# A change to a kernel

A Trainium2 kernel in raw Bass. Each change is traced through the code before it is run; then its result is given, and at the end why.

## The inputs

From the reference program:

~~~python
kernel_name = 'mk_flamingo_gated_d4_seqx_r8_63cf46'
~~~

The reference program's inputs, by name, type and shape:

~~~text
x: float32 [4, 256, 128]
ctx_1024: float32 [4, 1601, 128]
ctxb_2048x8: float32 [4, 1601, 8]
mask_1x1xSxS2_bk1: bool [1, 1, 256, 1601]
g_xattn: float32 [4]
g_ffn: float32 [4]
L0_xattn_Wq: float32 [128, 128]
L0_xattn_bq: float32 [128]
L0_xattn_Wk: float32 [128, 128]
L0_xattn_bk: float32 [128]
L0_xattn_Wv: float32 [128, 128]
L0_xattn_bv: float32 [128]
L0_xattn_Wo: float32 [128, 128]
L0_xattn_bo: float32 [128]
L0_ffn_W_fc: float32 [512, 128]
L0_ffn_ln_w: float32 [512]
L0_ffn_ln_b: float32 [512]
L0_ffn_W_proj: float32 [128, 512]
L1_xattn_q_w: float32 [128, 128]
L1_xattn_q_b: float32 [128]
L1_xattn_k_w: float32 [128, 128]
L1_xattn_k_b: float32 [128]
L1_xattn_v_w: float32 [128, 128]
L1_xattn_v_b: float32 [128]
L1_xattn_kg_w: float32 [128, 128]
L1_xattn_kg_b: float32 [128]
L1_xattn_vg_w: float32 [128, 128]
L1_xattn_vg_b: float32 [128]
L1_xattn_out_w: float32 [128, 128]
L1_xattn_out_b: float32 [128]
L1_xattn_gate: float32 []
L1_ffn_Wr: float32 [128, 8]
L1_ffn_W1: float32 [8, 128, 512]
L1_ffn_b1: float32 [8, 512]
L1_ffn_W2: float32 [8, 512, 128]
L1_ffn_b2: float32 [8, 128]
L2_xattn_wq: float32 [128, 128]
L2_xattn_wk: float32 [128, 128]
L2_xattn_wv: float32 [128, 128]
L2_xattn_wo: float32 [128, 128]
L2_ffn_w_freq_real: float32 [128, 128]
L2_ffn_w_freq_imag: float32 [128, 128]
L2_ffn_bias: float32 [128]
L3_xattn_Wq: float32 [128, 128]
L3_xattn_Wk: float32 [128, 128]
L3_xattn_Wv: float32 [128, 128]
L3_xattn_Wo: float32 [128, 128]
L3_ffn_gate_w: float32 [128, 8]
L3_ffn_gate_b: float32 [8]
L3_ffn_w1: float32 [8, 128, 256]
L3_ffn_b1: float32 [8, 256]
L3_ffn_w2: float32 [8, 256, 128]
L3_ffn_b2: float32 [8, 128]
~~~

## The kernel

This version passes the check below. Parts that the changes do not touch are left out, as marked.

~~~python
from contextlib import ExitStack
import concourse.bass as bass
from concourse import mybir
F32 = mybir.dt.float32
F16 = mybir.dt.float16
U8 = mybir.dt.uint8
ALU = mybir.AluOpType
ACT = mybir.ActivationFunctionType
AX = mybir.AxisListType
P = 128
B, S, D = 4, 256, 128
H, DH = 16, 8
S2 = 1601
TOK = B * S
LAYERS = 4
NT = TOK // P
QT = S // P
HG = 4
UNITS = B * H // HG
PAUSE = 2
PAIRS = HG // 2
R = 32
# ... lines 23 to 31 left out
FULL = S2 // P
TAIL = S2 - FULL * P
KT = FULL + 1
LKT = S // P
VW = D
E1, HID0, HID1, HID3 = 8, 512, 512, 256
def chunk_cols(nk):
    if nk == S2:
        w = S2 // 4
        return [(0, w + 1), (w, w + 1), (2 * w + 1, w), (3 * w + 1, w)]
    return [(0, nk)]
def ring(n, size):
    banks = [f % size for f in range(n)]
    if banks[-1] == banks[0]:
        banks[-1] = banks[-3]
    return banks
class Run:
    def __init__(self, index, layer, nk, mask, before):
# ... lines 50 to 56 stand in the diff
        self.kt = (nk + P - 1) // P
        self.fills = PAIRS * self.kt
        self.c = QT * PAIRS * len(self.chunks)
        self.uses = self.c + 1
        self.banks = ring(2 * self.fills, 3)
        self.u0 = before.u0 + UNITS if before else 0
        self.use0 = before.use0 + UNITS * before.uses if before else 0
        self.fill0 = before.fill0 + UNITS * before.fills if before else 0
        self.step0 = before.step0 + UNITS * before.kt if before else 0
    def step(self, j):
        n = len(self.chunks)
        if self.mask:
            qt, c, i = j // (2 * HG), j // HG % 2, (0, 2, 1, 3)[j % HG]
# ... lines 70 to 75 stand in the diff
        return next(d for d in range(1, 9) if self.banks[f - d] == self.banks[f])
    def use(self, n, k, first=False):
        return self.use0 + (k - (k > self.turn) if first else n * self.uses - 1 + k)
    def slot(self, par, k, first=False):
        return (k - (k > self.turn) if first else par + 1 + k) % 2
    def pieces(self, first=False):
        return [(k, None if k == self.turn else k - (k > self.turn)) for k in range(self.uses) if not (first and k == self.turn)]
def runs():
    out = []
    for layer, nk, mask in ((0, S2, False), (1, S, False), (1, S2, False), (2, S2, False), (3, S2, True)):
        out.append(Run(len(out), layer, nk, mask, out[-1] if out else None))
    return out
RUNS = runs()
LOCAL = 1
IN_DMAS = 16 * (1 + HG) // 2
FREE_SCORE, FREE_EXP, FREE_PT, FREE_PV = 2, 5, 2, 1
FREE_UP, FREE_HID, FREE_ACC, FREE_W = 4, 3, 8, 4
ROUTE_V = [(3, 12, 0), (15, 24, 12)]
SQUARE = [("L0_xattn_Wq", 0), ("L0_xattn_Wk", 0), ("L0_xattn_Wv", 0), ("L0_xattn_Wo", 0),
# ... lines 95 to 97 left out
          ("L3_xattn_Wq", 1), ("L3_xattn_Wk", 1), ("L3_xattn_Wv", 1), ("L3_xattn_Wo", 1)]
SQ = {n: i for i, (n, _) in enumerate(SQUARE)}
# ... lines 100 to 114 left out
NROW = _at
# ... lines 116 to 123 left out
def flamingo(nc, a, out):
    ctx = ExitStack()
    with ctx:
        def sb(name, shape, dt=F32):
            return ctx.enter_context(nc.sbuf_tensor(name, shape, dt))
        def sem(name):
            return ctx.enter_context(nc.semaphore(name))
# ... lines 131 to 135 left out
        wsq = sb("wsq", [P, len(SQUARE), D])
        ident = sb("ident", [P, P])
        ident16 = sb("ident16", [P, P], F16)
        mask_eye = sb("mask_eye", [P, P], F16)
        ones = sb("ones", [P, P])
        rows = sb("rows", [1, NROW])
# ... lines 142 to 144 left out
        ctxT = sb("ctxT", [P, 2, S2])
        k1c = sb("k1c", [P, 2, S2 + 1], F16)
        k2c = sb("k2c", [P, 2, S2 + 1], F16)
        v_all = sb("v_all", [P, B, KT, VW])
        v_loc = sb("v_loc", [P, B, LKT, VW])
        gate = sb("gate", [P, B, KT])
        gate_e = sb("gate_e", [P, B, KT])
        qf = sb("qf", [P, TOK])
        q1c = sb("q1c", [P, TOK], F16)
        q2c = sb("q2c", [P, TOK], F16)
        kp1 = [sb(f"kp1_{i}", [P, S2 + 1], F16) for i in range(2)]
        kp2 = [sb(f"kp2_{i}", [P, S2 + 1], F16) for i in range(2)]
        qp1 = [sb(f"qp1_{i}", [P, HG, S], F16) for i in range(2)]
        qp2 = [sb(f"qp2_{i}", [P, HG, S], F16) for i in range(2)]
        vg = [sb(f"vg_{i}", [P, KT, HG, R]) for i in range(2)]
        early_mem = [sb(f"early_{i}", [P, 2, HG, S]) for i in range(2)]
        pt = [m[:, 0, :, :] for m in early_mem]
        mx = [sb(f"mx_{i}", [P, QT * HG, 4]) for i in range(2)]
# ... lines 163 to 169 stand in the diff
        on_loc = sb("on_loc", [P, NT, D])
        rec = sb("rec", [P, NT, H])
        rec0 = sb("rec0", [P, NT, H])
# ... lines 173 to 207 left out
        early = early_mem[1][:, :, :, :].rearrange("p a b q -> p (a b q)")
        tern = early[:, 0:2 * HID0].rearrange("p (k d) -> p k d", k=2)
        tern_neg = early[:, 2 * HID0:4 * HID0].rearrange("p (k d) -> p k d", k=2)
# ... lines 211 to 216 stand in the diff
            "p (b k d) -> p b k d", b=2, d=D)
        mask8 = kp1[1][:, 0:S2].bitcast(U8).rearrange("p (t n) -> p t n", t=QT)
        wfc_raw = kp1[0][:, 0:2 * HID0].bitcast(F32).rearrange("p (c d) -> p c d", d=D)
        wpr_raw = kp2[0][:, 0:2 * HID0].bitcast(F32)
        gate_in = kp2[1][:, 0:2 * B * KT * 8].bitcast(F32).rearrange("p (b k c) -> p b k c", b=B, k=KT)
        above, tied = [k2c[:, i, 0:2 * NT * E1 * E1].bitcast(F32).rearrange("p (t e j) -> p t e j", t=NT, e=E1)
                       for i in range(2)]
        lk1, lk2 = [xn[:, 4 * i:4 * i + 4, :].rearrange("p t d -> p (t d)").bitcast(F16) for i in range(2)]
        free16 = v_all[:, :, :, :].rearrange("p b k d -> p (b k d)").bitcast(F16)
# ... lines 226 to 232 left out
        acc = on
        ytmp = on_loc
        pa = [ctx.enter_context(nc.psum_tensor(f"score_ring_{i}", [P, 2, 512], F32)) for i in range(2)]
        pe_ = [ctx.enter_context(nc.psum_tensor(f"exp_ring_{i}", [P, 512], F32)) for i in range(3)]
        po = ctx.enter_context(nc.psum_tensor("pv_bank", [P, 512], F32))
        PB = [pa[0][:, 0, :], pa[0][:, 1, :], pa[1][:, 0, :], pa[1][:, 1, :],
              pe_[0][:, :], pe_[1][:, :], pe_[2][:, :], po[:, :]]
        ctxT_d = dram("ctxT_d", [B, P, S2], F32)
        k_d = [dram(f"k_d{r.index}", [UNITS, P, r.nk], F16) for r in RUNS]
        q_d = [dram(f"q_d{l}", [UNITS, P, S], F16) for l in range(4)]
        ld_x, ld_w, ld_wt, ld_cols, ld_rows, ld_mask, ld_gate, ld_misc, ld_fc = [
            sem(n) for n in ("ld_x", "ld_w", "ld_wt", "ld_cols", "ld_rows", "ld_mask", "ld_gate", "ld_misc", "ld_fc")]
        consts = sem("consts")
        dconst = sem("dconst")
        padded0, padded = sem("padded0"), sem("padded")
        w_turned, w_kept = sem("w_turned"), sem("w_kept")
        prep_v = sem("prep_v")
        prep_a = sem("prep_a")
        prep_p = sem("prep_p")
        ctx_t, ctx_e = sem("ctx_t"), sem("ctx_e")
        prep_w, prep_p0, f_ve, f_rs, r_acc = [sem(n) for n in ("prep_w", "prep_p0", "f_ve", "f_rs", "r_acc")]
        ctx_in, ctx_out, c_ld, k_out, in1, in2, m_in, e_w = [
            [sem(f"{n}_{i}") for i in range(2)] for n in ("ctx_in", "ctx_out", "c_ld", "k_out", "in1", "in2", "m_in", "e_w")]
        ln_st, ln_mv, ln_ve, ln_rs, ln_xn, ln_t, ln_xt = [
            sem(n) for n in ("ln_st", "ln_mv", "ln_ve", "ln_rs", "ln_xn", "ln_t", "ln_xt")]
        q_ps, q_f, q_1, q_2, q_out, q_out2 = [sem(n) for n in ("q_ps", "q_f", "q_1", "q_2", "q_out", "q_out2")]
        k_ps, v_ps, k_1, k_2, v_ok = [sem(n) for n in ("k_ps", "v_ps", "k_1", "k_2", "v_ok")]
# ... lines 260 to 265 stand in the diff
            sem(n) for n in ("o_t", "o_rec", "o_inv", "o_n", "o_add", "on_t", "on_e", "y_ps", "y_t", "x_ok")]
        f_up, f_act, f_st0, f_st, f_n, f_t, f_ht, f_dn, f_x = [
            sem(n) for n in ("f_up", "f_act", "f_st0", "f_st", "f_n", "f_t", "f_ht", "f_dn", "f_x")]
# ... lines 269 to 275 stand in the diff
        row = lambda name, n: spread[:, ROW[name or "zero"]:ROW[name or "zero"] + n]
        def ln_at(layer, ffn):
            return 2 * layer + ffn
        @block.sync
        def _(sp):
            sp.dma_start(x[:, :, :], a["x"].rearrange("b (t p) d -> p (b t) d", p=P)).then_inc(ld_x, 16)
            def ctx_load(b):
                if b >= 2:
                    sp.wait_ge(ctx_t, 4 * (b - 1))
                sp.dma_start(ctx_raw[:, b % 2, 0:FULL, :],
                             a["ctx_1024"][b, 0:FULL * P, :].rearrange("(t p) d -> p t d", p=P)
                             ).then_inc(ctx_in[b % 2], 16)
                sp.dma_start(ctx_raw[0:TAIL, b % 2, FULL, :], a["ctx_1024"][b, FULL * P:S2, :]
                             ).then_inc(ctx_in[b % 2], 16)
            ctx_load(0)
            sp.wait_ge(dconst, 3)
# ... lines 292 to 298 left out
            for name, k in ROWS:
                if name != "zero":
                    src = a[name]
                    src = src.rearrange("(a n) -> a n", a=1) if len(src.shape) == 1 else src
                    sp.dma_start(rows[0:1, ROW[name]:ROW[name] + k], src).then_inc(ld_rows, 16)
            ctx_load(1)
            for b in range(B):
                sp.dma_start(gate_in[:, b, 0:FULL, :],
                             a["ctxb_2048x8"][b, 0:FULL * P, :].rearrange("(t p) c -> p t c", p=P)
                             ).then_inc(ld_gate, 16)
                sp.dma_start(gate_in[0:TAIL, b, FULL, :], a["ctxb_2048x8"][b, FULL * P:S2, :]).then_inc(ld_gate, 16)
# ... lines 310 to 317 left out
            def split_rows(dst, b, part):
                v = dst[4 * b:4 * b + 4].rearrange("g (i r) n -> (g i) r n", r=R)
                return v[:, DH * part:DH * part + DH, :]
            def constant_rows(r):
                for b in range(B):
                    sp.dma_start(k_d[r.index][4 * b:4 * b + 4].rearrange("g (i r) n -> (g i) r n", r=R)[:, KQ:R, :],
                                 one16[:, 0:r.nk]).then_inc(padded0, 16)
            def k_prep(r):
                g = r.ctx
                if r.layer == 0:
                    sp.wait_ge(dconst, 4)
                    constant_rows(r)
                    ctx_load(2)
                else:
                    for i in range(2):
                        sp.wait_ge(ctx_out[i], 16 * B // 2)
# ... lines 334 to 339 stand in the diff
                        sp.dma_start(ctxT_d[b], ctxT[:, b % 2, :]).then_inc(ctx_out[b % 2], 16)
                        if b == 0:
                            ctx_load(3)
                    elif b + 2 < B:
                        c_load(r, g, b + 2)
                    k_store(r, g, b)
                    if b == 1:
                        sp.wait_ge(q_out, 16 * (12 + 8 * r.layer))
                        if r.layer:
                            sp.wait_ge(q_out2, 16 * 4 * r.layer)
                        if r.layer == 0:
# ... lines 351 to 357 stand in the diff
                        else:
                            sp.wait_ge(k_out[0], 48 * (B // 2 * g + 1))
                        loads_start(RUNS[LOCAL] if r.layer == 1 else r)
# ... lines 361 to 365 left out
            def k_store(r, g, b):
                n = B * g + b
                sp.wait_ge(k_1, 4 * (n + 1))
                for part in (0, 2):
                    sp.dma_start(split_rows(k_d[r.index], b, part), k1c[:, b % 2, 0:S2]).then_inc(k_out[b % 2], 16)
                sp.wait_ge(k_2, 4 * (n + 1))
                sp.dma_start(split_rows(k_d[r.index], b, 1), k2c[:, b % 2, 0:S2]).then_inc(k_out[b % 2], 16)
            def q_store(l):
                sp.wait_ge(q_2, 2 * (l + 1))
                for b in range(B):
                    for part, src in ((0, q1c), (1, q1c), (2, q2c))[:2 if l else 3]:
                        sp.dma_start(split_rows(q_d[l], b, part), src[:, b * S:b * S + S]).then_inc(q_out, 16)
            def pass1(r, n, par):
                sp.dma_start(kp1[par][:, 0:r.nk], k_d[r.index][n]).then_inc(in1[par], 16)
                for i in range(HG):
                    sp.dma_start(qp1[par][R * i:R * i + KQ, i, :], q_d[r.layer][n, R * i:R * i + KQ, :]
                                 ).then_inc(in1[par], 16)
            def pass2(r, n, par):
                sp.dma_start(kp2[par][:, 0:r.nk], k_d[r.index][n]).then_inc(in2[par], 16)
                for i in range(HG):
                    sp.dma_start(qp2[par][R * i:R * i + KQ, i, :], q_d[r.layer][n, R * i:R * i + KQ, :]
                                 ).then_inc(in2[par], 16)
            def loads_start(r):
                pass1(r, 0, 0)
                pass1(r, 1, 1)
                if r.u0:
                    sp.wait_ge(fill, r.fill0)
                pass2(r, 0, 0)
            def loads(r):
                def maxima(n, par):
                    for h in range(PAIRS):
                        lo = 2 * R * h + KQ
                        sp.dma_start(qp2[par][lo:lo + 1, 2 * h:2 * h + 2, :], ms[par][2 * h:2 * h + 2, :]
                                     ).then_inc(m_in[par], 16)
                def unit(n, par, p1=True, p2=True, first=False):
                    sp.wait_ge(m_ok, r.u0 + n + 1)
                    sp.sem_inc(passed_sp, 1)
                    if p1:
                        pass1(r, n + 2, par)
                    sp.wait_ge(score_free, FREE_SCORE + (r.use(n + 1, r.turn) if p2 else
                                                         r.use0 + UNITS * r.uses - 1) + 1)
                    maxima(n, par)
                    if p2:
                        if not first:
                            sp.wait_ge(fill, r.fill0 + n * r.fills)
# ... lines 411 to 443 left out
            sp.dma_start(out.rearrange("b (t p) d -> p (b t) d", p=P), x[:, :, :]).then_inc(stored, 16)
            sp.wait_ge(stored, 16)
        @block.gpsimd
        def _(pool):
            pool.memset(ident[:, :], 0.0).then_inc(consts, 1)
            pool.memset(ident16[:, :], 0.0).then_inc(consts, 1)
            pool.memset(mask_eye[:, :], 0.0).then_inc(consts, 1)
# ... lines 451 to 466 left out
            def norm(s):
                for m in range(2):
                    half = slice(4 * m, 4 * m + 4)
                    pool.wait_ge(ln_mv, NT * s + 4 * m + 4)
                    pool.tensor_scalar(var_eps[:, half], mv[:, half, 1], LN_EPS, None, ALU.add).then_inc(ln_ve, 1)
                    pool.wait_ge(ln_ve, 2 * s + m + 1)
                    pool.tensor_tensor(rstd[:, half], var_eps[:, half], minus_half[:, half], ALU.pow).then_inc(ln_rs, 1)
            def local_store():
                pool.wait_ge(lk_2, 2)
                for b in range(B):
                    rows_ = k_d[LOCAL][4 * b:4 * b + 4].rearrange("g (i r) n -> (g i) r n", r=R)
# ... lines 478 to 480 left out
            def expert_bias(which, hid, bcol):
                cc = hid // P
                biases = cols[:, COL[bcol]:COL[bcol] + E1 * cc].rearrange("p (e c) -> p e c", c=cc)
                with pool.Fori(0, E1 // 2) as t:
                    for k in range(2):
# ... lines 486 to 488 left out
                        pool.sem_inc(passed_p, 1)
# ... lines 490 to 518 left out
            for l in range(LAYERS):
                norm(ln_at(l, 0))
                if l:
                    pool.wait_ge(q_2, 2 * (l + 1))
                    for b in range(B):
                        pool.dma_start(
                            q_d[l][4 * b:4 * b + 4].rearrange("g (i r) n -> (g i) r n", r=R)[:, 2 * DH:3 * DH, :],
                            q2c[:, b * S:b * S + S]).then_inc(q_out2, 16)
                if l == 1:
                    local_store()
                if l == 0:
                    weights([w for w in enumerate(SQUARE) if w[1][1]])
                    pool.wait_ge(dconst, 4)
# ... lines 532 to 536 left out
                    pool.wait_ge(prep_v, 3)
# ... lines 538 to 540 left out
                if l == 1:
                    pool.wait_ge(o_n, NT * 3)
                    pool.tensor_tensor(on[:, :, :], on[:, :, :], on_loc[:, :, :], ALU.add).then_inc(o_add, 1)
# ... lines 544 to 546 left out
                if l == 0:
                    for m in range(2):
                        half = slice(4 * m, 4 * m + 4)
                        pool.wait_ge(f_st, 4 * (m + 1))
                        pool.tensor_scalar(var_eps[:, half], mv[:, half, 1], LN_EPS, None, ALU.add
                                           ).then_inc(f_ve, 1)
                        pool.wait_ge(f_ve, m + 1)
                        pool.tensor_tensor(rstd[:, half], var_eps[:, half], minus_half[:, half], ALU.pow
                                           ).then_inc(f_rs, 1)
        @block.scalar
        def _(act):
            act.sem_inc(exped, FREE_EXP)
            act.sem_inc(o_ok, FREE_PV)
            act.sem_inc(e_act, FREE_UP)
            act.dma_start(mask8[:, :, :], a["mask_1x1xSxS2_bk1"].rearrange("a b (t p) n -> p (a b t) n", p=P)
                          ).then_inc(ld_mask, 16)
            act.dma_start(wfc_raw[:, :, :], a["L0_ffn_W_fc"].rearrange("(c p) d -> p c d", p=P)).then_inc(ld_fc, 16)
            act.dma_start(wpr_raw[:, :], a["L0_ffn_W_proj"]).then_inc(ld_fc, 16)
            def spread_vectors():
                act.wait_ge(prep_p, 1)
                act.activation(cols[:, :], PB[0][:, 0:NCOL], ACT.Copy).then_inc(prep_a, 1)
                act.wait_ge(prep_p, 2)
                act.activation(spread[:, 0:512], PB[1], ACT.Copy).then_inc(prep_a, 1)
                act.wait_ge(prep_p, 3)
                act.activation(spread[:, 512:NROW], PB[2][:, 0:NROW - 512], ACT.Copy).then_inc(prep_a, 1)
# ... lines 572 to 574 left out
            def weights():
                for m in range(0, len(TURNED), 4):
                    k = min(4, len(TURNED) - m)
# ... lines 578 to 583 stand in the diff
                act.activation(wfcT[:, :], PB[7], ACT.Copy).then_inc(prep_a, 1)
                act.wait_ge(prep_p, 5)
                act.activation(wprT[:, :, :], PB[4].rearrange("p (c d) -> p c d", c=4), ACT.Copy).then_inc(prep_a, 1)
                act.wait_ge(prep_p, 6)
                act.activation(a12[:, :, :], PB[5][:, 0:2 * D].rearrange("p (k d) -> p k d", k=2), ACT.Copy
                               ).then_inc(prep_a, 1)
                act.wait_ge(prep_p, 7)
                act.activation(mfreq[:, :], PB[6][:, 0:D], ACT.Copy, scale=1.0 / D).then_inc(prep_a, 1)
            def ctx_turned(b):
                if b >= 2:
                    act.wait_ge(ctx_out[b % 2], 16 * (b // 2))
                for m in range(4):
                    k = min(4 * P, S2 - m * 4 * P)
                    act.wait_ge(ctx_t, 4 * b + m + 1)
                    act.activation(ctxT[:, b % 2, m * 4 * P:m * 4 * P + k], PB[4 + m][:, 0:k], ACT.Copy
                                   ).then_inc(ctx_e, 1)
            def normT(s):
                for m in range(2):
                    act.wait_ge(ln_t, 2 * s + m + 1)
                    act.activation(xnT[:, m * 512:m * 512 + 512], PB[m], ACT.Copy).then_inc(ln_xt, 1)
            def k_split(r):
                g = r.ctx
                w = S2 // 4
                for b in range(B):
# ... lines 608 to 620 left out
                    for c in range(0 if BV[r.index] else 4):
                        k = 4 if c < 3 else 1
                        pr = P if c < 3 else TAIL
# ... lines 624 to 639 left out
            def attention(r):
                def evac(n):
                    act.wait_ge(pv, FREE_PT + r.step0 + (n + 1) * r.kt)
                    act.activation(o_all[:, n, :], po[:, 0:S], ACT.Copy).then_inc(o_ok, 1)
                def unit(n, par, prev=True):
                    for s in range(r.kt):
                        g = (par * r.kt + s) % 2
                        rows_ = r.keys(s)
                        act.wait_ge(pv, FREE_PT - 1 + r.step0 + n * r.kt + s)
                        for h in range(PAIRS):
                            act.wait_ge(fill, r.fill0 + n * r.fills + PAIRS * s + h + 1)
                            bank = pe_[r.banks[par * r.fills + PAIRS * s + h]]
                            act.activation(pt[g][0:rows_, 2 * h:2 * h + 2, :],
                                           bank[0:rows_, :].rearrange("p (i q) -> p i q", q=S),
                                           ACT.Exp).then_inc(exped, 1)
# ... lines 655 to 662 left out
            def post(l):
                for m in range(2):
                    act.wait_ge(on_t, 2 * l + m + 1)
                    act.activation(onT[:, m * 512:m * 512 + 512], PB[4 + m], ACT.Copy).then_inc(on_e, 1)
# ... lines 667 to 675 left out
            def route(which):
                for m in range(2):
                    sl = slice(m * 512, m * 512 + 512)
                    act.wait_ge(ln_xt, 2 * ln_at(2 * which + 1, 1) + m + 1)
                    act.activation(xs[0][:, sl], xnT[:, sl], ACT.Copy).then_inc(x_1, 1)
                act.wait_ge(r_v, ROUTE_V[which][0])
                act.activation(lex[:, :, :], lsh[:, :, :], ACT.Exp).then_inc(r_a, 1)
                for m in range(2):
                    act.wait_ge(r_ct, 2 * which + m + 1)
                    act.activation(combT[:, m * 512:m * 512 + 512], PB[2 + m][0:E1, :], ACT.Copy).then_inc(r_cc, 1)
# ... lines 686 to 701 left out
            for l in range(LAYERS):
# ... lines 703 to 706 left out
                for r in RUNS:
                    if r.layer == l and not r.local:
# ... lines 709 to 723 left out
        def _(dve):
            dve.memset(cols_raw[:, :], 0.0).then_inc(dconst, 1)
            dve.memset(rows[0:1, :], 0.0).then_inc(dconst, 1)
            dve.memset(gate_in[:, :, :, :], 0.0).then_inc(dconst, 1)
            dve.memset(one16[:, :], 1.0).then_inc(dconst, 1)
# ... lines 729 to 736 stand in the diff
                dve.tensor_reduce(wabs[:, 1:2], wpr_raw[:, :], AX.X, ALU.add, apply_absolute_value=True).then_inc(prep_w, 1)
                dve.wait_ge(prep_p0, 1)
                half = 0.5 / (HID0 * D)
                dve.tensor_scalar(whalf[:, 0, :], PB[7][:, 0:2], half, 0.5e-6, ALU.mult, ALU.add).then_inc(prep_w, 1)
# ... lines 741 to 750 left out
                dve.tensor_reduce(gate[:, :, :], gate_in[:, :, :, :], AX.X, ALU.add, apply_absolute_value=True
                                  ).then_inc(prep_v, 1)
                dve.wait_ge(prep_a, 6)
                dve.tensor_scalar(gate_e[:, :, :], gate_e[:, :, :], 1.0, None, ALU.add).then_inc(prep_v, 1)
                dve.wait_ge(prep_v, 2)
                dve.reciprocal(gate[:, :, :], gate_e[:, :, :]).then_inc(prep_v, 1)
                dve.tensor_scalar(lgate[:, 1:2], lgate[:, 0:1], 1.0, None, ALU.add).then_inc(prep_v, 1)
                dve.wait_ge(prep_v, 4)
# ... lines 759 to 770 stand in the diff
            dve.wait_ge(ld_x, 16)
            def statistics(s, m):
                if s:
                    dve.wait_ge(x_ok, NT * (s - 1) + 4 * m + 4)
# ... lines 775 to 785 left out
            def k_split(r):
                g = r.ctx
                w = S2 // 4
                for b in range(B):
# ... lines 790 to 801 left out
                    for c in range(4 if BV[r.index] else 0):
                        k = 4 if c < 3 else 1
                        pr = P if c < 3 else TAIL
# ... lines 805 to 833 left out
            def attention(r):
                cpt = 2 if r.mask else len(r.chunks)
                def piece(n, par, k, j, first):
# ... lines 837 to 840 left out
                    if r.mask:
                        dve.wait_ge(score_free, r.use(n, k, first) + (k != r.turn + 1))
                        dve.sem_inc(passed, 1)
                        dve.tensor_tensor_reduce(
# ... lines 845 to 847 left out
                            accum_out=mx[par][:, qt * HG + i, c // 2:c // 2 + 1]).then_inc(score_free, 1)
# ... lines 849 to 879 left out
            def heads_out(r):
                dst = on_loc if r.local else on
                bank = lambda T: PB[T % 4].rearrange("p (h c) -> p h c", c=R)
                for m in range(0, NT, 4):
                    for T in range(m, m + 4):
                        dve.wait_ge(o_t, NT * r.index + T + 1)
                        dve.tensor_scalar(rec0[:, T, :], bank(T)[:, :, DH], TINY, None, ALU.max).then_inc(o_rec, 1)
# ... lines 887 to 896 left out
            def residual(s, bank_of, bias, gate_col, ready, at, then):
                for m in range(2):
                    dve.wait_ge(ready, at + m + 1)
                    y = PB[bank_of + m].rearrange("p (k d) -> p k d", k=4)
                    if bias:
                        dve.tensor_tensor(ytmp[:, 4 * m:4 * m + 4, :], y,
                                          row(bias, D).unsqueeze(1).broadcast_to([P, 4, D]), ALU.add).then_inc(y_t, 1)
# ... lines 904 to 1064 left out
        def _(pe):
            pe.wait_ge(consts, 12)
            pe.sem_inc(pv, FREE_PT)
            pe.sem_inc(e_dn, FREE_HID)
            def ctx_turn(b):
                pe.wait_ge(ctx_in[b % 2], 32 * (b // 2 + 1))
                for m in range(4):
# ... lines 1072 to 1075 left out
                    for k in range(4 * m, min(4 * m + 4, KT)):
                        pr = P if k < FULL else TAIL
                        ins = pe.transpose(PB[4 + m][:, (k % 4) * P:(k % 4) * P + pr], ctx_raw[0:pr, b % 2, k, :],
                                           ident[0:pr, 0:pr])
                    ins.then_inc(ctx_t, 1)
            def spread_vectors():
# ... lines 1082 to 1084 left out
                pe.matmul(PB[1], ones[0:1, :], rows[0:1, 0:512], start=True, stop=True).then_inc(prep_p, 1)
                pe.matmul(PB[2][:, 0:NROW - 512], ones[0:1, :], rows[0:1, 512:NROW], start=True, stop=True
# ... lines 1087 to 1089 left out
            def weights():
                pe.wait_ge(k_2, 8)
                pe.wait_ge(v_ok, 8)
                pe.wait_ge(ld_wt, 16 * len(TURNED))
                for m in range(len(TURNED)):
# ... lines 1095 to 1100 stand in the diff
                for c in range(4):
                    ins = pe.transpose(PB[7][:, c * P:c * P + P], tern[:, 0, c * D:c * D + D], ident[:, :])
                ins.then_inc(prep_p, 1)
# ... lines 1104 to 1109 left out
                pe.matmul(PB[5][:, 0:D], wfreq[:, 1, :], S_, start=False, stop=True)
                pe.matmul(PB[5][:, D:2 * D], wfreq[:, 1, :], C_, start=True, stop=False)
                pe.matmul(PB[5][:, D:2 * D], wfreq[:, 0, :], N_, start=False, stop=True).then_inc(prep_p, 1)
# ... lines 1113 to 1119 stand in the diff
                    ins = pe.transpose(PB[T // 4][:, (T % 4) * P:(T % 4) * P + P], xn[:, T, :], ident[:, :])
                    if T % 4 == 3:
                        ins.then_inc(ln_t, 1)
            def kv(r):
                g = r.ctx
                w = S2 // 4
                pe.wait_ge(q_f, 2 * (r.layer + 1))
                for b in range(B):
# ... lines 1128 to 1142 left out
                    for c in range(4):
                        if b:
                            pe.wait_ge(v_ok, 4 * (n - 1) + c + 1)
                        for k in range(4 * c, min(4 * c + 4, KT)):
                            pr = P if k < FULL else TAIL
                            ins = pe.matmul(PB[4 + c][0:pr, (k % 4) * VW:(k % 4) * VW + VW],
                                            ctxT[:, b % 2, k * P:k * P + pr], sq(WV[r.index]), start=True, stop=True)
# ... lines 1150 to 1169 left out
            def attention(r):
                def turn(par, slot, use):
                    pe.wait_ge(score_free, use + FREE_SCORE - 1)
                    for qt in range(QT):
                        ins = pe.transpose(pa[slot][:, 0, :].bitcast(F16)[0:HG, qt * P:qt * P + P],
                                           m16[par][:, qt, :], ident16[:, :])
                    ins.then_inc(score, 1)
                def piece(n, par, k, first=False, half=0):
                    use, slot = r.use(n, k, first), r.slot(par, k, first)
                    if k == r.turn:
                        pe.wait_ge(m_ok, r.u0 + n)
                        turn(1 - par, slot, use)
                        return
                    j = k - (k > r.turn)
                    pe.wait_ge(score_free, use + FREE_SCORE - 1)
                    if k == 0:
                        pe.wait_ge(in1[par], IN_DMAS * (r.u0 + n - par + 2))
                    qt, banks = r.step(j)
# ... lines 1188 to 1196 stand in the diff
                    pe.wait_ge(exped, FREE_EXP + r.fill0 + n * r.fills + PAIRS * s + h - r.back(f) + 1)
                    if s == 0 and h == 0:
# ... lines 1199 to 1214 stand in the diff
                        pe.wait_ge(o_ok, r.u0 + n + 1)
                    pe.wait_ge(exped, FREE_EXP + r.fill0 + n * r.fills + PAIRS * (s + 1))
                    g, rows_ = (par * r.kt + s) % 2, r.keys(s)
                    for j in range(HG):
                        ins = pe.matmul(po[R * j:R * j + R, 0:S], vg[par][0:rows_, s, j, :], pt[g][0:rows_, j, :],
                                        start=(s == 0), stop=(s == r.kt - 1))
                    ins.then_inc(pv, 1)
                def unit(n, par, prev=True, ahead="unit"):
                    todo = [(1, k) for k in range(r.ahead, r.uses)] if ahead else []
                    if ahead == "unit":
                        todo += [None] * r.pause + [(2, k) for k in range(r.ahead)]
                    elif ahead:
                        todo += [None]
                    total, given = len(todo), 0
                    if ahead == "rest":
# ... lines 1230 to 1236 stand in the diff
                                    piece(n + d, (par + d) % 2, k, half=1 - h)
                                elif ahead == "rest" and PAIRS * s + h >= r.fills - r.gap:
                                    pe.wait_ge(m_ok, r.u0 + UNITS)
                                    turn(1, 1, r.use0 + UNITS * r.uses - 1)
                                elif ahead == "rest":
                                    break
                                given += 1
                        if s:
                            product(n, par, s - 1)
                        elif prev:
# ... lines 1247 to 1252 stand in the diff
                    piece(1, 1, k)
                unit(0, 0, prev=False)
                with pe.Fori(0, UNITS // 2 - 2) as t:
# ... lines 1256 to 1258 left out
                unit(UNITS - 2, 0, ahead="rest")
                unit(UNITS - 1, 1, ahead=None)
                product(UNITS - 1, 1, r.kt - 1)
            def heads_out(r, tiles):
                if tiles[0] == 0:
                    pe.wait_ge(score_free, FREE_SCORE + r.use0 + UNITS * r.uses)
                pe.wait_ge(o_ok, FREE_PV + r.u0 + (tiles[-1] // QT + 1) * HG)
                for T in tiles:
                    b, qt = T // QT, T % QT
                    if T >= 4:
                        pe.wait_ge(o_n, NT * r.index + T - 3)
                    for g in range(HG):
                        ins = pe.transpose(PB[T % 4][:, g * P:g * P + P], o_all[:, HG * b + g, qt * P:qt * P + P],
                                           ident[:, :])
                    ins.then_inc(o_t, 1)
            def project(l):
                if l == 1:
                    pe.wait_ge(o_add, 1)
                for T in range(NT):
                    ins = pe.transpose(PB[4 + T // 4][:, (T % 4) * P:(T % 4) * P + P], on[:, T, :], ident[:, :])
# ... lines 1279 to 1422 left out
~~~

## The check

Each version is built for the chip and then run in the instruction-level simulator with its race detector on. The run must end, and the outputs must be finite and agree with the reference within bounds. A version can fail by a data race, a semaphore race, a deadlock, NaN or inf, wrong values, a read of memory that it has not written, or a refusal by the build. The simulator fills memory that was never written with NaN and refuses most reads of bytes that still belong to an earlier tile. The race detector takes semaphore waits and drains, with what follows from them, as order. Queue order serves between TensorE's matmuls and transposes, except in the row-tile case below; on another engine it does not order a compute instruction's write after an earlier compute instruction's read, whatever the distance. It also counts as data races, when nothing orders them, two engines on one PSUM bank and 32-partition quadrant, reads included; two matmuls from different row tiles of one tiling mode into one bank and quadrant; and two Pool instructions in which different Q7 cores both read or both write the same 16 partitions, the cores being counted from each operand's start partition. A wait on an engine's compute instruction covers its earlier compute instructions. Most reads of SBUF or PSUM bytes last written under another tensor's name are refused, padding included.

## Change 1, to the kernel above

~~~diff
--- before.py
+++ after.py
@@ -50,7 +50,7 @@
         self.index, self.layer, self.nk, self.mask = index, layer, nk, mask
         self.ctx = {0: 0, 2: 1, 3: 2, 4: 3}.get(index)
         self.local = nk == S
-        self.turn, self.ahead = (2, 5) if self.local else (3, 7)
+        self.turn, self.ahead = (0, 5) if self.local else (3, 7)
         self.pause = 0 if self.local else PAUSE
         self.tail, self.gap = (3, 2) if self.local else (16, 6)
         self.chunks = chunk_cols(nk)
@@ -70,6 +70,8 @@
             return qt, [(i, 2 * c), (i, 2 * c + 1)]
         qt, c, m = j // (PAIRS * n), j // PAIRS % n, j % PAIRS
         return qt, [(m, c), (PAIRS + m, c)]
+    def rows(self, h):
+        return slice(0, P) if self.local else slice(2 * R * h, 2 * R * h + 2 * R)
     def keys(self, s):
         return min(P, self.nk - s * P)
     def back(self, f):
@@ -163,7 +165,7 @@
         nm = [sb(f"nm_{i}", [P, QT, HG]) for i in range(2)]
         m16 = [sb(f"m16_{i}", [P, QT, HG], F16) for i in range(2)]
         ms = [sb(f"ms_{i}", [HG, S], F16) for i in range(2)]
-        mask01 = sb("mask01", [P, QT, S2], F16)
+        maskT = sb("maskT", [P, KT, S], F16)
         mask_add = sb("mask_add", [P, QT, 4, S2 // 4 + 1], F16)
         o_all = sb("o_all", [P, UNITS, S])
         on = sb("on", [P, NT, D])
@@ -211,6 +213,9 @@
         h0 = o_all[:, :, :].rearrange("p u q -> p (u q)").rearrange("p (t n) -> p t n", n=HID0)
         hT = [m[:, :, :, :].rearrange("p a b q -> p (a b q)").rearrange("p (c n) -> p c n", c=4) for m in early_mem]
         one16 = v_loc[:, :, :, :].rearrange("p b k d -> p (b k d)").bitcast(F16)[:, 0:S2]
+        mask01 = [m[:, :, :].rearrange("p t d -> p (t d)").bitcast(F16)[:, 0:S2] for m in (on, on_loc)]
+        maskX = wsq[:, 0:SQ["L3_xattn_Wq"], :].rearrange("p k d -> p (k d)").bitcast(F16)[:, 0:KT * S].rearrange(
+            "p (k q) -> p k q", q=S)
         masked = [m.bitcast(F16)[:, 0:2 * (S2 // 4 + 1)].rearrange("p (z n) -> p z n", z=2)
                   for m in (wfcT[:, :], wprT[:, :, :].rearrange("p c d -> p (c d)"))]
         ctx_raw = o_all[:, :, :].rearrange("p u q -> p (u q)")[:, 0:2 * KT * D].rearrange(
@@ -260,6 +265,7 @@
         lk_ps, lk_1, lk_2, lk_out, lv_ok = [sem(n) for n in ("lk_ps", "lk_1", "lk_2", "lk_out", "lv_ok")]
         score, score_free = sem("score"), sem("score_free")
         mx_done, m_ok = sem("mx_done"), sem("m_ok")
+        mask_t, mask_e, prep_m, mask_x = [sem(n) for n in ("mask_t", "mask_e", "prep_m", "mask_x")]
         fill, exped = sem("fill"), sem("exped")
         pv, o_ok, vg_ok = sem("pv"), sem("o_ok"), sem("vg_ok")
         o_t, o_rec, o_inv, o_n, o_add, on_t, on_e, y_ps, y_t, x_ok = [
@@ -269,7 +275,8 @@
         r_ps, r_v, r_a, r_ct, r_cc, r_b = [sem(n) for n in ("r_ps", "r_v", "r_a", "r_ct", "r_cc", "r_b")]
         e_up, e_act, e_dn, e_acc, e_b = [sem(n) for n in ("e_up", "e_act", "e_dn", "e_acc", "e_b")]
         x_1, x_2, e_w1, e_w2, e_h2 = [sem(n) for n in ("x_1", "x_2", "e_w1", "e_w2", "e_h2")]
-        stored, passed, passed_sp, passed_p = [sem(n) for n in ("stored", "passed", "passed_sp", "passed_p")]
+        stored, passed, passed_sp, passed_p, passed_pe = [
+            sem(n) for n in ("stored", "passed", "passed_sp", "passed_p", "passed_pe")]
         block = ctx.enter_context(nc.Block())
         sq = lambda name: wsq[:, SQ[name], :]
         col = lambda name, k=0: cols[:, (COL[name] if name else ZCOL) + k:(COL[name] if name else ZCOL) + k + 1]
@@ -334,6 +341,10 @@
                     c_load(r, g, 0)
                     c_load(r, g, 1)
                 q_store(r.layer)
+                if r.mask:
+                    for i in range(2):
+                        sp.dma_start(maskX[2 * R * i:2 * R * i + 2 * R, :, :],
+                                     maskT[2 * R * (1 - i):2 * R * (1 - i) + 2 * R, :, :]).then_inc(mask_x, 16)
                 for b in range(B):
                     if r.layer == 0:
                         sp.wait_ge(ctx_e, 4 * b + 4)
@@ -351,7 +362,8 @@
                             sp.wait_ge(padded0, 16 * B)
                             sp.wait_ge(dconst, 9)
                             sp.wait_ge(prep_w, 10)
-                            sp.wait_ge(prep_v, 11)
+                            sp.wait_ge(prep_v, 10)
+                            sp.wait_ge(prep_m, QT)
                         if r.layer == 1:
                             sp.wait_ge(padded, 16 * B * (len(RUNS) - 1))
                             sp.wait_ge(lk_out, 16 * 12)
@@ -578,6 +590,13 @@
                     act.wait_ge(w_turned, m // 4 + 1)
                     act.activation(wsq[:, TURNED[m]:TURNED[m] + k, :], PB[m // 4][:, 0:k * D].rearrange(
                         "p (k d) -> p k d", k=k), ACT.Copy).then_inc(w_kept, 1)
+                for m in range((KT + 1) // 2):
+                    k = min(2, KT - 2 * m)
+                    pr = P if k == 2 else TAIL
+                    act.wait_ge(mask_t, m + 1)
+                    act.activation(maskT[0:pr, 2 * m:2 * m + k, :],
+                                   PB[m % 4].bitcast(F16)[0:pr, 0:k * S].rearrange("p (k q) -> p k q", q=S), ACT.Copy
+                                   ).then_inc(mask_e, 1)
                 act.wait_ge(prep_v, 1)
                 act.activation(gate_e[:, :, :], gate[:, :, :], ACT.Exp, scale=-10.0 / 8, bias=1.0).then_inc(prep_a, 1)
                 act.wait_ge(prep_p, 4)
@@ -729,8 +748,12 @@
             dve.memset(v_all[:, :, FULL, :], 0.0).then_inc(dconst, 1)
             for m in qp1 + qp2:
                 dve.memset(m[:, :, :], 0.0).then_inc(dconst, 1)
+            dve.memset(maskT[:, FULL, :], 0.0).then_inc(dconst, 1)
             def weights():
-                dve.wait_ge(dconst, 5)
+                dve.wait_ge(dconst, 10)
+                dve.wait_ge(ld_mask, 16)
+                for qt in range(QT):
+                    dve.tensor_copy(mask01[qt], mask8[:, qt, :]).then_inc(prep_m, 1)
                 dve.wait_ge(ld_fc, 32)
                 dve.tensor_reduce(wabs[:, 0:1], wfc_raw[:, :, :].rearrange("p c d -> p (c d)"), AX.X, ALU.add,
                                   apply_absolute_value=True).then_inc(prep_w, 1)
@@ -759,12 +782,10 @@
                 dve.reciprocal(lgate[:, 0:1], lgate[:, 1:2]).then_inc(prep_v, 1)
                 dve.wait_ge(prep_v, 5)
                 dve.tensor_scalar(lgate[:, 2:3], lgate[:, 0:1], -1.0, 1.0, ALU.mult, ALU.add).then_inc(prep_v, 1)
-                dve.wait_ge(ld_mask, 16)
-                dve.tensor_copy(mask01[:, :, :], mask8[:, :, :]).then_inc(prep_v, 1)
                 for c, (lo, w) in enumerate(chunk_cols(S2)):
                     dve.tensor_scalar(mask_add[:, :, c, 0:w], mask8[:, :, lo:lo + w], -BIG, None, ALU.mult
                                       ).then_inc(prep_v, 1)
-                dve.wait_ge(prep_v, 11)
+                dve.wait_ge(prep_v, 10)
             dve.sem_inc(score_free, FREE_SCORE)
             dve.sem_inc(e_acc, FREE_ACC)
             dve.sem_inc(e_w2, FREE_W)
@@ -1095,6 +1116,18 @@
                     ins = pe.transpose(PB[m // 4][:, (m % 4) * D:(m % 4) * D + D], wraw[:, m, :], ident[:, :])
                     if m % 4 == 3 or m == len(TURNED) - 1:
                         ins.then_inc(w_turned, 1)
+                pe.wait_ge(prep_m, QT)
+                for m in range((KT + 1) // 2):
+                    pe.wait_ge(w_kept, min(4, m + 1))
+                    if m >= 4:
+                        pe.wait_ge(mask_e, m - 3)
+                    for z in range(min(2, KT - 2 * m)):
+                        s = 2 * m + z
+                        pr = min(P, S2 - s * P)
+                        for qt in range(QT):
+                            ins = pe.transpose(PB[m % 4].bitcast(F16)[0:pr, z * S + qt * P:z * S + qt * P + P],
+                                               mask01[qt][:, s * P:s * P + pr], ident16[:, :])
+                    ins.then_inc(mask_t, 1)
                 pe.wait_ge(prep_w, 2)
                 pe.matmul(PB[7][:, 0:2], ones[:, :], wabs[:, :], start=True, stop=True).then_inc(prep_p0, 1)
                 pe.wait_ge(prep_w, 10)
@@ -1113,7 +1146,7 @@
                 pe.wait_ge(prep_a, 9)
                 pe.matmul(PB[6][:, 0:D], a12[:, 0, :], C_, start=True, stop=False)
                 pe.matmul(PB[6][:, 0:D], a12[:, 1, :], N_, start=False, stop=True).then_inc(prep_p, 1)
-                pe.wait_ge(w_kept, 4)
+                pe.wait_ge(mask_e, (KT + 1) // 2)
             def normT(s):
                 for T in range(NT):
                     pe.wait_ge(ln_xn, NT * s + T + 1)
@@ -1188,9 +1221,14 @@
                     w = r.chunks[banks[0][1]][1]
                     for z in (half, 1 - half):
                         i, c = banks[z]
-                        at, rows_ = r.chunks[c][0], slice(2 * R * (i // 2), 2 * R * (i // 2) + 2 * R)
-                        ins = pe.matmul(pa[slot][:, z, 0:w], qp1[par][rows_, i, qt * P:qt * P + P],
-                                        kp1[par][rows_, at:at + w], start=True, stop=True)
+                        at, rows_ = r.chunks[c][0], r.rows(i // 2)
+                        if r.mask:
+                            pe.sem_inc(passed_pe, 1)
+                        for t in range(2 if r.mask else 1):
+                            q = slice(2 * R * t, 2 * R * t + 2 * R) if r.mask else slice(0, P)
+                            ins = pe.matmul(pa[slot][q, z, 0:w],
+                                            qp1[par][rows_, i, qt * P + q.start:qt * P + q.stop],
+                                            kp1[par][rows_, at:at + w], start=True, stop=True)
                     ins.then_inc(score, 1)
                 def fills(n, par, s, h):
                     f = par * r.fills + PAIRS * s + h
@@ -1199,16 +1237,30 @@
                         pe.wait_ge(in2[par], IN_DMAS * (r.u0 + n - par + 2))
                         pe.wait_ge(m_in[par], 16 * (r.u0 + n - par + 2))
                     bank, rows_ = pe_[r.banks[f]], r.keys(s)
-                    half = slice(2 * R * h, 2 * R * h + 2 * R)
-                    ins = pe.matmul(bank[0:rows_, :], kp2[par][half, s * P:s * P + rows_],
-                                    qp2[par][half, 2 * h:2 * h + 2, :], start=True, stop=True, skip_group_check=r.mask)
-                    if r.mask:
-                        for qt in range(QT):
-                            ins = pe.matmul(bank[0:rows_, :].rearrange("p (i q) -> p i q", q=S)[:, :, qt * P:qt * P + P],
-                                            mask01[:, qt, s * P:s * P + rows_],
-                                            mask_eye[:, :].unsqueeze(1).broadcast_to([P, 2, P]),
-                                            start=False, stop=True, skip_group_check=True)
-                    ins.then_inc(fill, 1)
+                    pe.matmul(bank[0:rows_, :], kp2[par][r.rows(h), s * P:s * P + rows_],
+                              qp2[par][r.rows(h), 2 * h:2 * h + 2, :], start=True, stop=True).then_inc(fill, 1)
+                def masked_fills(n, par, s):
+                    f = par * r.fills + PAIRS * s
+                    if s == 0:
+                        pe.wait_ge(in2[par], IN_DMAS * (r.u0 + n - par + 2))
+                        pe.wait_ge(m_in[par], 16 * (r.u0 + n - par + 2))
+                    for h in range(PAIRS):
+                        pe.wait_ge(exped, FREE_EXP + r.fill0 + n * r.fills + PAIRS * s + h - r.back(f + h) + 1)
+                    pe.sem_inc(passed_pe, 1)
+                    tiles = [(h, t, min(2 * R, r.keys(s) - 2 * R * t)) for h in range(PAIRS) for t in range(2)]
+                    for h, t, m in tiles:
+                        at = s * P + 2 * R * t
+                        pe.matmul(pe_[r.banks[f + h]][2 * R * t:2 * R * t + m, :], kp2[par][r.rows(h), at:at + m],
+                                  qp2[par][r.rows(h), 2 * h:2 * h + 2, :], start=True, stop=True, skip_group_check=True)
+                    for h, t, m in tiles:
+                        at = 2 * R * h
+                        ins = pe.matmul(
+                            pe_[r.banks[f + h]][2 * R * t:2 * R * t + m, :].rearrange("p (i q) -> p i q", q=S),
+                            mask_eye[r.rows(h), at:at + m],
+                            (maskT if h == t else maskX)[r.rows(h), s, :].unsqueeze(1).broadcast_to([2 * R, 2, S]),
+                            start=False, stop=True, skip_group_check=True)
+                        if t == 1:
+                            ins.then_inc(fill, 1)
                 def product(n, par, s):
                     if s == 0:
                         pe.wait_ge(vg_ok, r.u0 + n + 1)
@@ -1230,7 +1282,10 @@
                         total = len(todo) * r.fills // r.tail
                     for s in range(r.kt):
                         for h in range(PAIRS):
-                            fills(n, par, s, h)
+                            if not r.mask:
+                                fills(n, par, s, h)
+                            elif h == 0:
+                                masked_fills(n, par, s)
                             while given < min(len(todo), (PAIRS * s + h + 1) * total // r.fills):
                                 if todo[given]:
                                     d, k = todo[given]
@@ -1247,6 +1302,8 @@
                             product(n - 1, 1 - par, r.kt - 1)
                         if ahead is None and s == r.kt // 2:
                             heads_out(r, range(0, NT // 2))
+                if r.mask:
+                    pe.wait_ge(mask_x, 32)
                 for k, _ in r.pieces(first=True):
                     piece(0, 0, k, first=True)
                 for k in range(r.ahead):
~~~

### Trace

1. Hunks in order.
- `Run.turn`: the local run goes from 2 to 0. `ahead` stays 5.
- `rows(h)`: 128 rows for local, 64 otherwise.
- `mask01` (SBUF tensor) becomes `maskT`. `mask01` is now a view of `on` and `on_loc`, and `maskX` a view of `wsq`.
- New semaphores `mask_t, mask_e, prep_m, mask_x, passed_pe`.
- SP: two `maskX` DMAs. The `prep_v` wait drops from 11 to 10, plus `prep_m`.
- ACT: seven copies PSUM to `maskT` in banks 0-3.
- DVE: memset of `maskT[:, FULL, :]`, and `mask01` copies moved to the start of `weights`.
- PE: mask transposes, the final wait becomes `mask_e`, score matmuls are split for mask, fills use `rows(h)`, `masked_fills` is new, and `mask_x` is awaited.

2. Local constants. `nk == S` gives chunks `[(0, 256)]`, so c = 2*2*1 = 4 and uses = 5. `pieces(first=True)` leaves out k == turn = 0, so k = 1, 2, 3, 4 with uses 0..3 (`k - (k > self.turn)`). Unit 1 has k = 0..4 with uses 4..8, unit 2 has 9..13. Slots: the first unit has 0, 1, 0, 1 and unit 1 (par 1) has 0, 1, 0, 1, 0. Unit 2 (par 0) starts at slot 1. Alternation holds, so numbering is not the fault.

3. Can the earlier turn deadlock? The prologue runs unit 0's four pieces, then `piece(1, 1, 0)`, which waits `m_ok >= u0 + 1`. Unit 0's maxima need only those four scores. SP's `maxima(0)` waits `score_free` for use(1, 0) + 1, which comes with that turn. No printed wait makes a cycle. DVE's handling of the turn is left out (lines 849 to 879).

4. What else in `piece` depends on k? In order:
`if k == r.turn: pe.wait_ge(m_ok, r.u0 + n); turn(1 - par, slot, use); return`
`j = k - (k > r.turn)`
`pe.wait_ge(score_free, use + FREE_SCORE - 1)`
`if k == 0: pe.wait_ge(in1[par], IN_DMAS * (r.u0 + n - par + 2))`
With turn 2, k = 0 was a score piece and took the `in1` wait. With turn 0, k = 0 returns first. The first unit has no k = 0. In unit 1, k = 0 is a turn, and k = 1..4 fail the test. The same holds for every unit. So PE never waits on `in1` in the local run.

5. Does another wait order the load before the read? The writer is `pass1`: `sp.dma_start(kp1[par][:, 0:r.nk], ...).then_inc(in1[par], 16)` and four `qp1` DMAs, issued by `loads_start(RUNS[LOCAL])`. The reader is `pe.matmul(pa[slot][q, z, 0:w], qp1[par][rows_, ...], kp1[par][rows_, ...])`. For unit 0, k = 1, PE has only the `score_free` wait, raised by DVE for PSUM. DVE's printed lines do not touch `in1`. SP issues `pass2` after `pass1`, but does not wait for `pass1` to land. `in2` and `m_in` are awaited only in `fills`, after these pieces. The Trainium skill's DMA page says completion is not FIFO per issuing engine and that only the full semaphore count shows a DMA's data landed. So the `in2` wait, which comes after these pieces, does not stand in for `in1`. For unit 2, `pass1(r, 2, 0)` is issued after `m_ok >= u0 + 1`, and PE's k = 1 waits `m_ok >= u0 + 2` through the turn, which says nothing about that DMA landing either. SP's left-out lines 411 to 443 could hold a wait, but PE's first score matmuls would still need an edge from it, and SP's printed `m_ok` waits are met only after them. Data race on `kp1`/`qp1`.

6. Mask preparation. FULL = 12, TAIL = 65, KT = 13. `on` holds 8*128 fp32 = 2048 fp16 per partition, enough for 1601. The dconst total rises from 9 to 10 with the `maskT` memset, and DVE waits 10 before its copies; `prep_m` 2 then releases PE. `prep_v` loses one increment, 11 to 10, and both printed waits follow. `mask8` in `kp1[1]` stays protected from the first loads by `prep_v` 10 and `prep_m` 2.

7. Transposes: m = 0 waits `w_kept` 1 and writes bank 0; m = 3 waits 4 and writes bank 3; m = 4 waits `mask_e` 1 and reuses bank 0; m = 6 has one s = 12, pr = 65, and waits `mask_e` 3. A row of 512 fp16 is 1 KiB, inside the bank. fp16 output with even runs fits the PSUM page's transpose rule. ACT's copies match in count, seven. Rows 65..127 of slice 12 come from the memset.

8. `maskX` needs 13*256 fp16 = 1664 fp32 per partition, 13 matrices of `wsq`. The full list is left out, so that size cannot be confirmed. The two DMAs give 32 on `mask_x`, which PE awaits in full. `maskX` rows 0-63 are `maskT` rows 64-127, as h = 0, t = 1 needs.

9. `masked_fills`: head pair h uses row tile h and bank `r.banks[f + h]`. f = 0 gives banks 0 and 1; f = 26 gives 2 and 0; f = 50 gives 2 and, by the ring fix, 1. The pairs are distinct, so within one `masked_fills` call the two row tiles do not share a bank. The mask matmul keeps row tile h. At s = 12, m is 64 and then 1. Its `has_written` effect: for one bank, t = 0 clears quadrants 0-1 and t = 1 clears from quadrant 2 on, and the additions follow all four starts. That is sound. The `exped` waits look back at least 2, so f + 1 needs nothing from f.

10. Masked score pieces: both z entries share i, hence one row tile, with z choosing the bank. Local with 128 rows: each head's `qp1` has data only in its own 24 rows, the remainder zero from memset, so the sums stay right if the data has landed.

11. Weighing. The mask rework holds in its printed parts. The moved turn removes the only `in1` wait of the local run in layer 1, and this happens on every schedule: PE reads `kp1` and `qp1` with no edge from the DMA that fills them. Stale values could follow, but the race detector would be expected to report the unordered accesses first. The forecast is a data race.

Verdict before the run: it fails with a data race (chance of passing: 4 in 100).

### Result

The version failed with a data race.

~~~text
RaceCondition: Single-core race (core 0)
READ(kp1_0) without proper synchronization with prior op WRITE(kp1_0) that updates in1_0 to 656, but this READ only waited on in1_0 >= 640. The prior op is SDMA packets on HWDGE queue of SP (qSPDynamicHW) engines 0,1,2,3,4,5,6,7,8,9,10,11,12,13,14,15 (#287 on engine 0).
Prior Instruction I-375 :  SP DMACopy wait:S[lk_out]>=192 out=[dt.float16@kp1_0_set:[[1602, 128], [1, 256]]] in=[dt.float16@k_d1_set:[[256, 128], [1, 256]]] queue=qSPDynamicHW mode=Copy oob_is_err=True cce_op=AluOpType.bypass single_packet=False ant_dge_precooked=True  update:S[in1_0]+=16
Current Instruction I-8994 :  PE Matmult wait:S[score_free]>=273 out=[dt.float32@score_ring_0_set:[[1024, 128], [1, 256]]] in=[dt.float16@kp1_0_set:[[1602, 128], [1, 256]], dt.float16@qp1_0_set:[[1024, 128], [1, 128]]] start_tensor_calc=True stop_tensor_calc=True tile_size=(128, 128) tile_position=(0, 0) 
~~~

## Trying a fix

Steps 4 and 5 found it. The `READ(kp1_0)` is unit 0's first local score matmul, at `score_free` 273. Its `in1_0` knowledge, 640, is run 0's eight loads of 80; the first local DMA makes 656, and the skipped wait asked for 720. Testing `j == 0` keeps `turn` at 0.

~~~diff
--- before.py
+++ after.py
@@ -1216,5 +1216,5 @@
                     j = k - (k > r.turn)
                     pe.wait_ge(score_free, use + FREE_SCORE - 1)
-                    if k == 0:
+                    if j == 0:
                         pe.wait_ge(in1[par], IN_DMAS * (r.u0 + n - par + 2))
                     qt, banks = r.step(j)
~~~

In the local run `j == 0` falls on k = 1, in the first unit too; with `turn` 3 it stays on k = 0, so the other runs are unchanged. The count 720 is complete after five DMAs, and SP issues each later `pass1` on `m_ok`, which precedes the wait, so no cycle appears. The remaining risk is a fault hidden until now, in left-out DVE lines that handle the earlier turn or in the later masked run. Chance of passing: 82 in 100.

The patched version passed the check.

The run confirms that `j == 0` closes the race, and that neither the local run at `turn` 0 nor the masked run hid a fault that this check finds; the patched version was not run on a chip. It cures the fault: the true edge from load to matmul is back, with no order beyond it. Nothing of the change is given up, and the printed code shows no second place to mend. The mask hunks passed together, none alone.

## Why change 1 failed

A read needs an order after the DMA that fills its bytes, and a wait for that DMA's full semaphore increment gives it, as the Trainium skill's DMA page says. One wait at a unit's first score piece serves all its pieces, since PE's later matmuls follow it. Before the change the local turn stood at k = 2, so k = 0 was that piece and took the wait. A chip could likewise multiply stale keys or queries (not run).

The trace in hindsight. The cause was reached as well as the outcome. Step 4 decided it, by ordering the early return before `if k == 0:`; step 5 showed that no `score_free` or `m_ok` wait replaces it. Recounted, these hold: uses 0..3, 4..8, 9..13; `prep_v` 10; the `dconst` total 10; ring banks 2 and 1 at f = 50. Step 10's "own 24 rows" rests on `KQ`, whose line is left out. Step 8 left the size of `wsq` open, and step 3 left DVE's handling of the turn open. The patched version keeps all three, so for this check they cause no failure.

To carry over. When a constant moves a special step to another index of a loop, check every test on that raw index after the step's early return, above all one that guards the wait for the loop's inputs.
